# A change to a kernel

A Trainium2 kernel in raw Bass. Each change is traced through the code before it is run; then its result is given, and at the end why.

## The inputs

From the reference program:

~~~python
kernel_name = 'mk_gps_d1_gnn_r8_e2eb9b'
~~~

The reference program's inputs, by name, type and shape:

~~~text
x: float32 [6250, 256]
src: int32 [106250]
dst: int32 [106250]
edge_attr_64: float32 [106250, 64]
L0_gnn_u: float32 [64, 128]
L0_gnn_W1: float32 [448, 512]
L0_gnn_b1: float32 [512]
L0_gnn_W2: float32 [512, 256]
L0_gnn_b2: float32 [256]
L0_mix_Wq: float32 [4, 256, 256]
L0_mix_Wk: float32 [4, 256, 256]
L0_mix_Wv: float32 [4, 256, 256]
L0_mix_Wo: float32 [4, 256, 256]
L0_mix_bo: float32 [4, 256]
L0_mix_ln1_g: float32 [4, 256]
L0_mix_ln1_b: float32 [4, 256]
L0_mix_W1: float32 [4, 256, 1024]
L0_mix_b1: float32 [4, 1024]
L0_mix_W2: float32 [4, 1024, 256]
L0_mix_b2: float32 [4, 256]
L0_mix_ln2_g: float32 [4, 256]
L0_mix_ln2_b: float32 [4, 256]
L0_ffn_router_w: float32 [32, 256]
L0_ffn_router_b: float32 [32]
L0_ffn_W1: float32 [32, 256, 64]
L0_ffn_b1: float32 [32, 64]
L0_ffn_W2: float32 [32, 64, 256]
L0_ffn_b2: float32 [32, 256]
~~~

## The kernel

This version passes the check below. Parts that the changes do not touch are left out, as marked.

~~~python
from contextlib import ExitStack
import concourse.bass as bass
from concourse import mybir
F32 = mybir.dt.float32
F32R = mybir.dt.float32r
I32 = mybir.dt.int32
U32 = mybir.dt.uint32
ALU = mybir.AluOpType
ACT = mybir.ActivationFunctionType
AX = mybir.AxisListType.X
P = 125
TILES = 50
D = 256
KC = D // 128
PAIR = 2
GROUPS = TILES // PAIR
GT = PAIR * P
N = P * TILES
LAYERS = 4
HEADS = 8
DH = D // HEADS
FF = 4 * D
FC = FF // 128
EA = 64
EDGES = 106250
ECOL = EDGES // P
ROW = EA + 1
SEG = 512
SEGR = SEG // 128
ETILES = -(-EDGES // SEG)
ESEGS = ETILES + TILES - 1
CH = 17
CHUNKS = ECOL // CH
GH = 512
GHC = GH // 128
GLOB = 128
EXP = 32
EH = 64
YROW = D + 4
FSEGS = TILES + EXP - 1
EPS = 1e-5
LN_STEPS = 17
RSQRT_MAGIC = float(0x5f3759df)
RND = 8388608.0
ROWS_LN = LAYERS * KC
NROW = 4 * ROWS_LN + LAYERS * FC + GHC + 1
NCONST = 9 + 128 // DH
SCALE = DH ** -0.25
SORT_DVE = 13
SPARE = ETILES * SEG - EDGES
SPARE_P = SPARE // 2
def build(nc, x, src, edge_attr, u, gW1, gb1, gW2, gb2, Wq, Wk, Wv, Wo, bo, ln1_g, ln1_b, mW1, mb1, mW2, mb2,
          ln2_g, ln2_b, rw, rb, fW1, fb1, fW2, fb2, out):
    edges_sorted = nc.dram_tensor("edges_sorted", (ETILES * SEG, ROW), F32, kind="Internal").ap()
    tokens_sorted = nc.dram_tensor("tokens_sorted", (N, YROW), F32, kind="Internal").ap()
# ... lines 56 to 58 left out
    with ctx:
        def sb(name, shape, dt=F32, where=None):
            return (where or ctx).enter_context(nc.sbuf_tensor(name, shape, dt))
        def both(name, shape, where=None):
            return [sb(f"{name}_{n}", shape, F32R, where) for n in ("hi", "lo")]
        bank = [ctx.enter_context(nc.psum_tensor(f"bank{i}", [128, 512], F32)) for i in range(8)]
        PT, PQ, PQT, PM, PH0, PH1, PY, PS = bank
        PH = [PH0, PH1]
        res = sb("res", [P, TILES, YROW])
        ident = sb("ident", [128, 128])
# ... lines 69 to 75 left out
        ekind = sb("ekind", [128, ESEGS])
# ... lines 77 to 137 left out
        k_place.close()
        layers.close()
        gnn = ExitStack()
        agg = sb("agg", [P, TILES, ROW], F32, gnn)
        g1 = both("g1", [128, 3, GH], gnn)
        g2 = both("g2", [128, GHC, D], gnn)
        raw_g1 = sb("raw_g1", [128, 3, GH], F32, gnn)
        raw_g2 = sb("raw_g2", [128, GHC, D], F32, gnn)
        raw_gu = sb("raw_gu", [128, GH], F32, gnn)
        g1col = sb("g1col", [128, GHC], F32, gnn)
        gb2_b = sb("gb2_b", [P, D], F32, gnn)
        rows_in = [sb(f"rows_in{i}", [128, SEGR, ROW], F32, gnn) for i in range(4)]
        kb = sb("kb", [128, 2, SEGR], F32, gnn)
        oh = [sb(f"oh{i}", [128, SEGR, P], F32R, gnn) for i in range(2)]
        ehl = [sb(f"ehl{i}", [128, SEGR, 2 * EA + 2], F32R, gnn) for i in range(2)]
        x_in = sb("x_in", [P, 2, PAIR, D], F32, gnn)
        xn = sb("xn", [P, PAIR, D], F32, gnn)
        an = sb("an", [P, PAIR, EA], F32, gnn)
        crec = sb("crec", [P, 2, PAIR, 1], F32, gnn)
        cT = both("cT", [128, 3, GT], gnn)
        ghid = [sb(f"ghid{i}", [128, 2, GT], F32, gnn) for i in range(2)]
        ghh = [both(f"ghh{i}", [128, 2, GT], gnn) for i in range(2)]
# ... lines 160 to 186 left out
        def sems(names):
            return [ctx.enter_context(nc.semaphore(n)) for n in names.split()]
        src_loaded, x_loaded, rows_loaded, w_qk, w_vo, w_1, w_2 = sems("src_loaded x_loaded rows_loaded w_qk w_vo w_1 w_2")
# ... lines 190 to 193 left out
        sort_dve, r_table, pos_ready, f_posi = sems("sort_dve r_table pos_ready f_posi")
        key_staged, scattered0, scattered1, spare_rows, spare_written = sems("key_staged scattered0 scattered1 spare_rows spare_written")
# ... lines 196 to 203 left out
        b_x1, = sems("b_x1")
        b_H, b_gelu, b_hhi, b_hlo, b_Y, b_x2 = sems("b_H b_gelu b_hhi b_hlo b_Y b_x2")
        s_in0, s_in1, s_in2, s_in3, s_kb, s_oh, s_hi = sems("s_in0 s_in1 s_in2 s_in3 s_kb s_oh s_hi")
        s_lo, s_pe, s_add, s_add2, s_ones = sems("s_lo s_pe s_add s_add2 s_ones")
        gcol_pe, gcol_ready, n_in0, n_in1, n_xn, n_an, n_T = sems("gcol_pe gcol_ready n_in0 n_in1 n_xn n_an n_T")
        n_hi, n_lo, n_H, n_relu, n_hhi, n_hlo, n_Y, n_y = sems("n_hi n_lo n_H n_relu n_hhi n_hlo n_Y n_y")
        n_z, n_zT, n_zTs, n_log, n_top, rw_T, rw_ready = sems("n_z n_zT n_zTs n_log n_top rw_T rw_ready")
        f_bias, f_ones, f_scat, f_in0, f_in1, f_in2, f_z = sems("f_bias f_ones f_scat f_in0 f_in1 f_in2 f_z")
        f_T, f_zT, f_h, f_hs, f_hT, f_hTs, f_o = sems("f_T f_zT f_h f_hs f_hT f_hTs f_o")
        f_row, f_idx, f_out0, f_out1, f_out2 = sems("f_row f_idx f_out0 f_out1 f_out2")
        ATTR, SCATTERED, S_IN = [attr0, attr1], [scattered0, scattered1], [s_in0, s_in1, s_in2, s_in3]
        N_IN, F_IN, F_OUT = [n_in0, n_in1], [f_in0, f_in1, f_in2], [f_out0, f_out1, f_out2]
        def mm(o, left, right, start, stop):
            return nc.tensor.matmul(o, left, right, start=start, stop=stop, skip_group_check=True)
        def mm3(o, left, right, start, stop):
            (lh, ll), (rh, rl) = left, right
            mm(o, lh, rh, start, False)
            mm(o, lh, rl, False, False)
            return mm(o, ll, rh, False, stop)
        def counted(eng, value):
            if isinstance(value, int):
                return value
            register = eng.alloc_register()
            eng.reg_mov(register, value)
            return register
        def at(halves, *where):
            return [h[where] for h in halves]
        def pipeline(eng, depth, body):
            for i in range(depth):
                body(i, lambda d, i=i: d <= i)
            with eng.Fori(depth, GROUPS) as i:
                body(i, lambda d: True)
            for i in range(GROUPS, GROUPS + depth):
                body(i, lambda d, i=i: i - d < GROUPS)
        LN_LAST = 1 + 2 * LAYERS + 1
        def h_keys(l, g):
            return l * (3 * GROUPS) + g
        def h_attn(l, g):
            return l * (3 * GROUPS) + (g + GROUPS)
        def h_mlp(l, g):
            return l * (3 * GROUPS) + (g + 2 * GROUPS)
        def chunks(b, k=KC, n=GT):
            return b[:, 0:k * n].rearrange("p (k n) -> p k n", k=k)
        def pair(t, g, n=D):
            return t[:, bass.ds(g * PAIR, PAIR), 0:n]
        def f32(ap):
            return ap.bitcast(F32)
        block = ctx.enter_context(nc.Block())
        @block.sync
        def _(sp):
# ... lines 254 to 261 left out
            def weights(w, l, n):
                return w[bass.ds(l, 1), :, :].rearrange("l (k p) n -> p (l k) n", p=128)
# ... lines 264 to 291 left out
            for slot in range(2):
                sp.wait_ge(SCATTERED[slot], 16 * CH * (CHUNKS // 2))
            sp.wait_ge(spare_written, 16)
            def load_segment(n, slot):
                first = sp.value_load(efirst_i[0:1, bass.ds(n, 1)], min_val=0, max_val=(ETILES - 1) * SEG)
                if not (isinstance(n, int) and n < 4):
                    sp.wait_ge(s_lo, n - 3)
                    sp.wait_ge(s_kb, n - 3)
                sp.dma_start(rows_in[slot][:, :, :],
                             edges_sorted[bass.ds(first, SEG), :].rearrange("(p r) c -> p r c", r=SEGR)).then_inc(S_IN[slot], 16)
            for n in range(4):
                load_segment(n, n)
# ... lines 304 to 307 left out
            def load_x(g, slot):
                sp.dma_start(x_in[:, slot, :, :], x_rows[:, bass.ds(g * PAIR, PAIR), :]).then_inc(N_IN[slot], 16)
            load_x(0, 0)
            load_x(1, 1)
            with sp.Fori(1, GROUPS // 2) as q:
                for slot in range(2):
                    sp.wait_ge(n_y, 3 * (2 * q + (slot - 1)))
                    load_x(2 * q + slot, slot)
            sp.wait_ge(n_y, 3 * (GROUPS - 2))
            load_x(GROUPS - 1, 0)
            sp.wait_ge(n_top, 6 * GROUPS)
            for k in range(KC):
# ... lines 320 to 324 left out
            sp.wait_ge(f_scat, 16 * TILES)
            sp.wait_ge(r_table, 2)
            def load_tokens(n, slot):
                first = sp.value_load(ffirst_i[0:1, bass.ds(n, 1)], min_val=0, max_val=N - P)
                rows = tokens_sorted[bass.ds(first, P), :]
                if not isinstance(n, int):
                    used, placed = counted(sp, n - 2), counted(sp, 2 * (n - 2))
                    sp.wait_ge(f_row, used)
                    sp.wait_ge(f_idx, placed)
                sp.dma_start(yin[slot][:, :], rows).then_inc(F_IN[slot], 16)
# ... lines 335 to 340 left out
        def _(pool):
# ... lines 342 to 362 left out
            def load_attr(c, slot):
                pool.dma_start(stage[:, slot, :, 0:EA], edge_rows[:, bass.ds(c * CH, CH), :]).then_inc(ATTR[slot], 16)
            def scatter(q, slot):
                c = 2 * q + slot
                nc.gpsimd.tensor_copy(idx[:, slot, :], pos_i[:, bass.ds(c * CH, CH)]).then_inc(key_staged, 1)
                nc.gpsimd.tensor_copy(stage[:, slot, :, EA], src_f[:, bass.ds(c * CH, CH)]).then_inc(key_staged, 1)
                staged, loaded = counted(pool, 2 * c + 2), counted(pool, 16 * q + 16)
                pool.wait_ge(pos_ready, 1)
                pool.wait_ge(key_staged, staged)
                pool.wait_ge(ATTR[slot], loaded)
                for j in range(CH):
                    nc.gpsimd.indirect_dma_start(
                        out=edges_sorted, out_offset=bass.IndirectOffsetOnAxis(ap=idx[:, slot, j:j + 1], axis=0),
                        in_=stage[:, slot, j, :], in_offset=None).then_inc(SCATTERED[slot], 16)
            nc.gpsimd.memset(pos_f, 0.0).then_inc(e_acc, 1)
            def place(b, slot):
                pool.wait_ge(e_rank, b + 1)
                nc.gpsimd.tensor_tensor(krank[slot][:, :], krank[slot][:, :], kmask[slot][:, :], ALU.mult).then_inc(e_mul, 1)
                pool.wait_ge(e_acc, b + 1)
                pool.wait_ge(e_mul, b + 1)
                nc.gpsimd.tensor_tensor(pos_f, pos_f, krank[slot][:, :], ALU.add).then_inc(e_acc, 1)
            with pool.Fori(0, TILES // 2) as q:
                for slot in range(2):
                    place(2 * q + slot, slot)
            pool.wait_ge(pos_ready, 1)
            load_attr(0, 0)
            load_attr(1, 1)
            scatter(0, 0)
            scatter(0, 1)
            with pool.Fori(1, CHUNKS // 2) as q:
                for slot in range(2):
                    pool.wait_ge(SCATTERED[slot], 16 * CH * q)
                    load_attr(2 * q + slot, slot)
                for slot in range(2):
                    scatter(q, slot)
            nc.gpsimd.iota(res[:, :, D + 2], pattern=[[1, TILES]], base=0, channel_multiplier=TILES,
                           allow_small_or_imprecise_dtypes=True).then_inc(f_ones, 1)
            pool.wait_ge(f_ones, 1)
            pool.wait_ge(f_posi, 1)
            for t in range(TILES):
                nc.gpsimd.indirect_dma_start(
                    out=tokens_sorted, out_offset=bass.IndirectOffsetOnAxis(ap=fpos_i[:, t:t + 1], axis=0),
                    in_=res[:, t, :], in_offset=None).then_inc(f_scat, 16)
            def put(n, slot):
                rows, places = counted(pool, n + 1), counted(pool, 2 * n + 2)
                pool.wait_ge(f_scat, 16 * TILES)
                pool.wait_ge(f_row, rows)
                pool.wait_ge(f_idx, places)
                nc.gpsimd.indirect_dma_start(
                    out=out, out_offset=bass.IndirectOffsetOnAxis(ap=oidx[slot][:, :], axis=0),
                    in_=orow[slot][:, :], in_offset=None, bounds_check=N - 1, oob_is_err=False).then_inc(F_OUT[slot], 16)
# ... lines 414 to 416 left out
            for slot in range(3):
                pool.wait_ge(F_OUT[slot], 16 * (FSEGS // 3))
        @block.scalar
        def _(act):
            def ident_act(o, i, **kw):
                return nc.scalar.activation(o, i, ACT.Identity, **kw)
            def normalise(o, st, g, done):
                for j in range(PAIR):
                    t = g * PAIR + j
                    a = ident_act(o[:, j, :], res[:, bass.ds(t, 1), 0:D].rearrange("p a d -> p (a d)"),
                                  scale=st[:, bass.ds(t, 1), 0:1].rearrange("p a d -> p (a d)"),
                                  bias=st[:, bass.ds(t, 1), 1:2].rearrange("p a d -> p (a d)"))
                a.then_inc(done, 1)
            def split_hi(o, i, loaded, count, done):
                act.wait_ge(loaded, count)
                nc.scalar.copy(o, i).then_inc(done, 1)
# ... lines 433 to 446 left out
                def affine_of(col, n):
                    act.wait_ge(h_T, n + 1)
                    act.wait_ge(h_lo, n)
                    for k in range(KC):
                        a = ident_act(affine[:, k, :], chunks(PT)[:, k, :], scale=lcol[:, col + k:col + k + 1],
                                      bias=lcol[:, col + KC + k:col + KC + k + 1])
                    a.then_inc(h_aff, 1)
                def h_high(n, read, count):
                    act.wait_ge(h_aff, n + 1)
                    act.wait_ge(read, count)
                    nc.scalar.copy(hT[0][:, :, :], affine[:, :, :]).then_inc(h_hi, 1)
# ... lines 458 to 474 left out
                def key_exp(g, slot):
                    n = l * GROUPS + g
                    if not isinstance(g, int):
                        act.wait_ge(g_pe, n - 1)
                    normalise(xh[slot], lnst, g, g_xh)
                    act.wait_ge(g_dk, n + 1)
                    nc.scalar.activation(ek[:, slot, :, :], ek[:, slot, :, :], ACT.Exp, scale=SCALE).then_inc(g_ek, 1)
# ... lines 482 to 507 left out
                    def gelu(c):
                        if c >= 2 or live(3):
                            act.wait_ge(b_Y, 4 * n2 + c - 1)
                        act.wait_ge(b_H, 4 * n2 + c + 1)
                        for j in range(2):
                            a = nc.scalar.activation(hid[c % 2][:, j, :], chunks(PH[c % 2])[:, j, :], ACT.Gelu,
                                                     bias=lcol[:, 4 * KC + 2 * c + j:4 * KC + 2 * c + j + 1])
                        a.then_inc(b_gelu, 1)
                        act.wait_ge(b_gelu, 4 * n2 + c + 1)
                        nc.scalar.copy(hidh[c % 2][0][:, :, :], hid[c % 2][:, :, :]).then_inc(b_hhi, 1)
# ... lines 518 to 532 left out
            act.wait_ge(gw_raw, 80)
            nc.scalar.copy(g1[0][:, 0:2, :], raw_g1[:, 0:2, :]).then_inc(gw_hi, 1)
            nc.scalar.copy(g1[0][0:EA, 2, :], raw_g1[0:EA, 2, :]).then_inc(gw_hi, 1)
            nc.scalar.copy(g2[0][:, :, :], raw_g2[:, :, :]).then_inc(gw_hi, 1)
            act.wait_ge(rw_T, 1)
            nc.scalar.copy(rwT[:, :, :], chunks(PT, KC, EXP)).then_inc(rw_ready, 1)
            def seg_hi(n, slot, turn):
                act.wait_ge(S_IN[slot], 16 * turn + 16)
                if not (isinstance(n, int) and n < 2):
                    act.wait_ge(s_pe, n - 1)
                nc.scalar.copy(ehl[slot % 2][:, :, 0:EA], rows_in[slot][:, :, 0:EA]).then_inc(s_hi, 1)
            for n in range(4):
                seg_hi(n, n, 0)
            with act.Fori(1, ESEGS // 4) as q:
                for slot in range(4):
                    seg_hi(4 * q + slot, slot, q)
            seg_hi(ESEGS - 1, 0, ESEGS // 4)
            def graph(i, live):
                if live(0):
                    act.wait_ge(n_T, i)
                    for slot in range(2):
                        act.wait_ge(N_IN[slot], 16 * ((i + 2 - slot) // 2))
                    for j in range(PAIR):
                        xin = x_in[:, bass.ds(i % 2, 1), j, :].rearrange("p a d -> p (a d)")
                        t = i * PAIR + j
                        a = ident_act(xn[:, j, :], xin, scale=xst[:, bass.ds(t, 1), 0:1].rearrange("p a d -> p (a d)"),
                                      bias=xst[:, bass.ds(t, 1), 1:2].rearrange("p a d -> p (a d)"))
                    a.then_inc(n_xn, 1)
                if live(1):
                    for c in range(2):
                        act.wait_ge(n_H, 2 * (i - 1) + c + 1)
                        for j in range(2):
                            a = nc.scalar.activation(ghid[c][:, j, :], chunks(PH[c])[:, j, :], ACT.Relu,
                                                     bias=g1col[:, 2 * c + j:2 * c + j + 1])
                        a.then_inc(n_relu, 1)
                        act.wait_ge(n_relu, 2 * (i - 1) + c + 1)
                        nc.scalar.copy(ghh[c][0][:, :, :], ghid[c][:, :, :]).then_inc(n_hhi, 1)
                if live(0):
                    act.wait_ge(n_T, i + 1)
                    act.wait_ge(n_H, 2 * i)
                    nc.scalar.copy(cT[0][:, 0:2, :], chunks(PT)).then_inc(n_hi, 1)
                    nc.scalar.copy(cT[0][0:EA, 2, :], PS[0:EA, 0:GT]).then_inc(n_hi, 1)
            pipeline(act, 1, graph)
            act.wait_ge(ln_stats, LN_LAST + 1)
            def route(i, live):
                if live(0):
                    act.wait_ge(n_zT, i)
                    for j in range(PAIR):
                        row = res[:, bass.ds(i * PAIR + j, 1), :].rearrange("p a d -> p (a d)")
                        a = ident_act(zt[:, j, :], row[:, 0:D], scale=row[:, D:D + 1], bias=row[:, D + 1:D + 2])
                    a.then_inc(n_z, 1)
                if live(1):
                    act.wait_ge(n_zT, i)
                    act.wait_ge(n_log, i - 1)
                    nc.scalar.copy(zT[:, :, :], chunks(PQ)).then_inc(n_zTs, 1)
            pipeline(act, 1, route)
            def expert(n, slot, turn):
                act.wait_ge(F_IN[slot], 16 * turn + 16)
                act.wait_ge(f_T, n)
                y = yin[slot]
                ident_act(zs[:, :], y[:, 0:D], scale=y[:, D:D + 1], bias=y[:, D + 1:D + 2]).then_inc(f_z, 1)
                act.wait_ge(f_h, n + 1)
                act.wait_ge(f_hT, n)
                nc.scalar.activation(hs[:, :], PM[0:P, 0:EH], ACT.Relu).then_inc(f_hs, 1)
                act.wait_ge(f_hT, n + 1)
                act.wait_ge(f_o, n)
                nc.scalar.copy(hsT[0:EH, :], PQT[0:EH, 0:P]).then_inc(f_hTs, 1)
# ... lines 600 to 603 left out
        def _(dve):
            def moments(tiles, t):
                for j in range(PAIR):
                    nc.vector.bn_stats(bn[:, bass.ds(t + j, 1), :].rearrange("p a d -> p (a d)"), tiles[j]).then_inc(ln_st, 1)
            def rstd_all(o, seq):
                steps = [0]
                def step(instruction):
                    instruction.then_inc(ln_step, 1)
                    steps[0] += 1
                def stepped(n=None):
                    dve.wait_ge(ln_step, LN_STEPS * seq + (n or steps[0]))
                two_mean, half_diff, m2, diff2, var_sum, var = (lnt[:, r, :] for r in range(6))
                dve.wait_ge(ln_st, TILES * (seq + 1))
                step(nc.vector.tensor_tensor(two_mean, bn[:, :, 1], bn[:, :, 4], ALU.add))
                step(nc.vector.tensor_tensor(half_diff, bn[:, :, 1], bn[:, :, 4], ALU.subtract))
                step(nc.vector.tensor_tensor(m2, bn[:, :, 2], bn[:, :, 5], ALU.add))
                stepped(2)
                step(nc.vector.tensor_tensor(diff2, half_diff, half_diff, ALU.mult))
                stepped()
                step(nc.vector.scalar_tensor_tensor(out=var_sum, in0=diff2, scalar=D / 4.0, in1=m2, op0=ALU.mult, op1=ALU.add))
                stepped()
                step(nc.vector.tensor_scalar(var, var_sum, 1.0 / D, EPS, ALU.mult, ALU.add))
                stepped()
                step(nc.vector.tensor_scalar(lnt_i[:, :], var.bitcast(I32), 1, None, ALU.logical_shift_right))
                stepped()
                y = lnt[:, 6, :]
                step(nc.vector.tensor_scalar(y.bitcast(I32), lnt_i[:, :], -1.0, RSQRT_MAGIC, ALU.mult, ALU.add))
                for r in range(3):
                    vy, h, y_next = lnt[:, 7, :], lnt[:, 8, :], (lnt[:, 9, :], lnt[:, 6, :], o[:, :, 0])[r]
                    stepped()
                    step(nc.vector.tensor_tensor(vy, var, y, ALU.mult))
                    stepped()
                    step(nc.vector.scalar_tensor_tensor(out=h, in0=vy, scalar=-0.5, in1=y, op0=ALU.mult, op1=ALU.mult))
                    stepped()
                    step(nc.vector.scalar_tensor_tensor(out=y_next, in0=h, scalar=1.5, in1=y, op0=ALU.add, op1=ALU.mult))
                    y = y_next
                stepped()
                assert steps[0] == LN_STEPS
                nc.vector.scalar_tensor_tensor(out=o[:, :, 1], in0=two_mean, scalar=-0.5, in1=o[:, :, 0],
                                               op0=ALU.mult, op1=ALU.mult).then_inc(ln_stats, 1)
            def tile_rows(t, g):
                return [t[:, bass.ds(g * PAIR + j, 1), 0:D].rearrange("p a d -> p (a d)") for j in range(PAIR)]
            def split_lo(o, i, hi, count, done):
                dve.wait_ge(done[0], count)
                nc.vector.tensor_tensor(o, i, f32(hi), ALU.subtract).then_inc(done[1], 1)
# ... lines 649 to 723 left out
            def add_rows(g, what, done):
                nc.vector.tensor_tensor(pair(res, g), pair(res, g), what, ALU.add).then_inc(done, 1)
            def h_low(n):
                dve.wait_ge(h_hi, n + 1)
                nc.vector.tensor_tensor(hT[1][:, :, :], affine[:, :, :], f32(hT[0][:, :, :]), ALU.subtract).then_inc(h_lo, 1)
            def kind_mask(b, slot):
                if not (isinstance(b, int) and b < 2):
                    dve.wait_ge(e_acc, b)
                nc.vector.tensor_scalar(kmask[slot][:, :], tile_of, iota_seg[0:P, bass.ds(b, 1)], None, ALU.is_equal).then_inc(e_mask, 1)
            def kind_rank(b, slot):
                dve.wait_ge(e_mask, b + 1)
                nc.vector.tensor_tensor_scan(krank[slot][:, :], ones[0:P, 0:1].to_broadcast((P, ECOL)), kmask[slot][:, :],
                                             base[:, bass.ds(b, 1)], ALU.mult, ALU.add).then_inc(e_rank, 1)
# ... lines 737 to 746 left out
                def keys(i, live):
                    if live(1):
                        h_low(h_keys(l, i - 1))
                    if live(2):
                        n = l * GROUPS + (i - 2)
                        dve.wait_ge(a_ks, n + 1)
                        dve.wait_ge(a_max, n)
                        nc.vector.tensor_tensor(kmax[:, :, :], kmax[:, :, :], pair(ksb, i - 2), ALU.max).then_inc(a_max, 1)
# ... lines 755 to 765 left out
                def key_exp(g, slot):
                    n = l * GROUPS + g
                    if not isinstance(g, int):
                        dve.wait_ge(g_esum, n - 1)
                        dve.wait_ge(g_pe, n - 1)
                    nc.vector.tensor_tensor(ek[:, slot, :, :], pair(ksb, g), mbc[:, :].unsqueeze(1).to_broadcast((P, PAIR, D)),
                                            ALU.subtract).then_inc(g_dk, 1)
                def add_exp(g, slot):
                    n = l * GROUPS + g
                    dve.wait_ge(g_ek, n + 1)
                    dve.wait_ge(g_esum, n)
                    nc.vector.tensor_tensor(esum[:, :, :], esum[:, :, :], ek[:, slot, :, :], ALU.add).then_inc(g_esum, 1)
# ... lines 778 to 846 left out
                    def hid_lo(c):
                        dve.wait_ge(b_hhi, 4 * n2 + c + 1)
                        nc.vector.tensor_tensor(hidh[c % 2][1][:, :, :], hid[c % 2][:, :, :], f32(hidh[c % 2][0][:, :, :]),
                                                ALU.subtract).then_inc(b_hlo, 1)
# ... lines 851 to 886 left out
            dve.wait_ge(ln_stats, LN_LAST)
            nc.vector.memset(agg[:, :, :], 0.0).then_inc(s_ones, 1)
            for i in range(2):
                nc.vector.memset(f32(ehl[i][:, :, EA:EA + 2]), 1.0).then_inc(s_ones, 1)
            dve.wait_ge(gw_hi, 3)
            nc.vector.tensor_tensor(g1[1][:, 0:2, :], raw_g1[:, 0:2, :], f32(g1[0][:, 0:2, :]), ALU.subtract).then_inc(gw_lo, 1)
            nc.vector.tensor_tensor(g1[1][0:EA, 2, :], raw_g1[0:EA, 2, :], f32(g1[0][0:EA, 2, :]), ALU.subtract).then_inc(gw_lo, 1)
            nc.vector.tensor_tensor(g2[1][:, :, :], raw_g2[:, :, :], f32(g2[0][:, :, :]), ALU.subtract).then_inc(gw_lo, 1)
            dve.wait_ge(gcol_pe, 1)
            nc.vector.tensor_tensor(g1col[:, :], PS[:, 0:2 * GHC:2], cols[:, NROW - 1 - GHC:NROW - 1], ALU.add).then_inc(gcol_ready, 1)
            dve.wait_ge(s_ones, 3)
            def seg_add(n, par):
                tile = dve.value_load(ekind_i[0:1, bass.ds(n, 1)], min_val=0, max_val=TILES - 1)
                o = agg[:, bass.ds(tile, 1), :].rearrange("p a c -> p (a c)")
                ps = [PS, PM][par][0:P, 0:2 * EA + 2]
                dve.wait_ge(s_pe, n + 1)
                dve.wait_ge(s_add2, n)
                nc.vector.tensor_tensor(o, o, ps[:, 0:EA + 1], ALU.add).then_inc(s_add, 1)
                dve.wait_ge(s_add, n + 1)
                nc.vector.tensor_tensor(o[:, 0:EA], o[:, 0:EA], ps[:, EA + 2:2 * EA + 2], ALU.add).then_inc(s_add2, 1)
            def seg_prep(n, slot, turn):
                par = slot % 2
                dve.wait_ge(S_IN[slot], 16 * turn + 16)
                nc.vector.tensor_scalar(kb[:, par, :], rows_in[slot][:, :, EA], ekind[:, bass.ds(n, 1)], None,
                                        ALU.subtract).then_inc(s_kb, 1)
                dve.wait_ge(s_kb, n + 1)
                if not (isinstance(n, int) and n < 2):
                    dve.wait_ge(s_pe, n - 1)
                for j in range(SEGR):
                    a = nc.vector.tensor_scalar(oh[par][:, j, :], iota_node[:, :], kb[:, par, j:j + 1], None, ALU.is_equal)
                a.then_inc(s_oh, 1)
                dve.wait_ge(s_hi, n + 1)
                nc.vector.tensor_tensor(ehl[par][:, :, EA + 2:2 * EA + 2], rows_in[slot][:, :, 0:EA],
                                        f32(ehl[par][:, :, 0:EA]), ALU.subtract).then_inc(s_lo, 1)
            for n in range(4):
                seg_prep(n, n, 0)
                if n > 0:
                    seg_add(n - 1, (n - 1) % 2)
            with dve.Fori(1, ESEGS // 4) as q:
                for slot in range(4):
                    seg_prep(4 * q + slot, slot, q)
                    seg_add(4 * q + (slot - 1), (slot - 1) % 2)
            seg_prep(ESEGS - 1, 0, ESEGS // 4)
            seg_add(ESEGS - 2, 1)
            seg_add(ESEGS - 1, 0)
            dve.wait_ge(s_add2, ESEGS)
            def graph(i, live):
                if live(0):
                    sums = pair(agg, i, ROW)
                    dve.wait_ge(n_T, i)
                    nc.vector.tensor_scalar(crec[:, 0, :, :], sums[:, :, EA:ROW], 1.0, None, ALU.max).then_inc(n_an, 1)
                    dve.wait_ge(n_an, 3 * i + 1)
                    nc.vector.reciprocal(crec[:, 1, :, :], crec[:, 0, :, :]).then_inc(n_an, 1)
                    dve.wait_ge(n_an, 3 * i + 2)
                    nc.vector.tensor_tensor(an[:, :, :], sums[:, :, 0:EA], crec[:, 1, :, :].to_broadcast((P, PAIR, EA)), ALU.mult).then_inc(n_an, 1)
                if live(1):
                    for c in range(2):
                        dve.wait_ge(n_hhi, 2 * (i - 1) + c + 1)
                        nc.vector.tensor_tensor(ghh[c][1][:, :, :], ghid[c][:, :, :], f32(ghh[c][0][:, :, :]), ALU.subtract).then_inc(n_hlo, 1)
                if live(0):
                    dve.wait_ge(n_hi, 2 * i + 2)
                    nc.vector.tensor_tensor(cT[1][:, 0:2, :], chunks(PT), f32(cT[0][:, 0:2, :]), ALU.subtract).then_inc(n_lo, 1)
                    nc.vector.tensor_tensor(cT[1][0:EA, 2, :], PS[0:EA, 0:GT], f32(cT[0][0:EA, 2, :]), ALU.subtract).then_inc(n_lo, 1)
                if live(1):
                    g = i - 1
                    dve.wait_ge(n_Y, g + 1)
                    add_rows(g, PY[0:P, :].rearrange("p (j d) -> p j d", j=PAIR), n_y)
                    dve.wait_ge(n_y, 3 * g + 1)
                    add_rows(g, x_in[:, bass.ds(g % 2, 1), :, :].rearrange("p a j d -> p (a j) d"), n_y)
                    dve.wait_ge(n_y, 3 * g + 2)
                    add_rows(g, gb2_b[:, :].unsqueeze(1).to_broadcast((P, PAIR, D)), n_y)
                    added = counted(dve, 3 * g + 3)
                    dve.wait_ge(x_loaded, 16)
                    dve.wait_ge(n_y, added)
                    moments(tile_rows(res, g), g * PAIR)
            pipeline(dve, 1, graph)
            rstd_all(res[:, :, D:D + 2], LN_LAST)
            with dve.Fori(0, GROUPS) as g:
                dve.wait_ge(n_log, g + 1)
                dve.wait_ge(n_top, 6 * g)
                nc.vector.tensor_tensor(logit[:, :, :], PM[0:P, 0:PAIR * EXP].rearrange("p (j e) -> p j e", j=PAIR),
                                        rb_b[:, :].unsqueeze(1).to_broadcast((P, PAIR, EXP)), ALU.add).then_inc(n_top, 1)
                biased, found = counted(dve, 6 * g + 1), counted(dve, 6 * g + 3)
                dve.wait_ge(rw_raw, 32)
                dve.wait_ge(n_top, biased)
                for j in range(PAIR):
                    nc.vector.max(best[:, j, :], logit[:, j, :]).then_inc(n_top, 1)
                dve.wait_ge(rw_raw, 32)
                dve.wait_ge(n_top, found)
                for j in range(PAIR):
                    nc.vector.max_index(besti[:, j, :], best[:, j, :], logit[:, j, :]).then_inc(n_top, 1)
                dve.wait_ge(n_top, 6 * g + 5)
                nc.vector.tensor_copy(res[:, bass.ds(g * PAIR, PAIR), D + 3], besti[:, :, 0]).then_inc(n_top, 1)
            dve.wait_ge(n_top, 6 * GROUPS)
            nc.vector.tensor_copy(fexp[:, :], res[:, :, D + 3]).then_inc(e_conv, 1)
            dve.wait_ge(e_conv, 6)
            count_kinds(fexp[:, :], fscr[0][:, :], EXP, P, FSEGS, fkind, fkind_i, ffirst_i, 1)
# ... lines 984 to 1003 left out
        def _(pe):
            def transposes(o, i, n, k=KC):
                for j in range(PAIR):
                    for c in range(k):
                        a = nc.tensor.transpose(o[0:128, c, j * n:(j + 1) * n], i[:, j, c * 128:(c + 1) * 128], ident[0:n, 0:n])
                return a
# ... lines 1010 to 1024 left out
            def xhat_T(n):
                pe.wait_ge(h_xh, n + 1)
                pe.wait_ge(h_aff, n)
                transposes(chunks(PT), xh[0], P).then_inc(h_T, 1)
# ... lines 1029 to 1050 left out
                def weighted(g, slot):
                    n = l * GROUPS + g
                    pe.wait_ge(g_ek, n + 1)
                    pe.wait_ge(g_xh, n + 1)
                    for j in range(PAIR):
                        for k in range(KC):
                            a = mm(PQT[:, k * D:(k + 1) * D], xh[slot][:, j, k * 128:(k + 1) * 128], ek[:, slot, j, :],
                                   isinstance(g, int) and g == 0 and j == 0 and k == 0, False)
                    a.then_inc(g_pe, 1)
# ... lines 1060 to 1109 left out
                    def up(c):
                        if c >= 2 or live(3):
                            pe.wait_ge(b_gelu, 4 * n2 + c - 1)
                        for m in range(2):
                            for k in range(KC):
                                a = mm3(chunks(PH[c % 2])[:, m, :], at(w1, slice(None), k, slice((2 * c + m) * 128, (2 * c + m + 1) * 128)),
                                        at(hT, slice(None), k, slice(None)), k == 0, k == KC - 1)
                        a.then_inc(b_H, 1)
                    def down(c, n):
                        pe.wait_ge(b_hlo, 4 * n + c + 1)
                        for m in range(2):
                            for j in range(PAIR):
                                a = mm3(PY[0:P, j * D:(j + 1) * D], at(hidh[c % 2], slice(None), m, slice(j * P, (j + 1) * P)),
                                        at(w2, slice(None), 2 * c + m, slice(None)), c == 0 and m == 0 and j == 0, False)
                        a.then_inc(b_Y, 1)
# ... lines 1125 to 1150 left out
            pe.wait_ge(gcol_ready, 1)
            pe.wait_ge(s_ones, 3)
            def segment(n, par):
                pe.wait_ge(s_oh, n + 1)
                pe.wait_ge(s_lo, n + 1)
                if not (isinstance(n, int) and n < 2):
                    pe.wait_ge(s_add2, n - 1)
                for j in range(SEGR):
                    a = mm([PS, PM][par][0:P, 0:2 * EA + 2], oh[par][:, j, :], ehl[par][:, j, :], j == 0, j == SEGR - 1)
                a.then_inc(s_pe, 1)
            for n in range(4):
                segment(n, n % 2)
            with pe.Fori(1, ESEGS // 4) as q:
                for slot in range(4):
                    segment(4 * q + slot, slot % 2)
            segment(ESEGS - 1, 0)
            pe.wait_ge(gw_lo, 3)
            pe.wait_ge(s_add2, ESEGS)
            pe.wait_ge(rw_ready, 1)
            def graph(i, live):
                if live(0):
                    pe.wait_ge(n_xn, i + 1)
                    pe.wait_ge(n_an, 3 * i + 3)
                    pe.wait_ge(n_lo, 2 * i)
                    transposes(chunks(PT), xn, P)
                    for j in range(PAIR):
                        a = nc.tensor.transpose(PS[0:EA, j * P:(j + 1) * P], an[:, j, :], ident[0:P, 0:P])
                    a.then_inc(n_T, 1)
                if live(1):
                    g = i - 1
                    pe.wait_ge(n_lo, 2 * g + 2)
                    for c in range(2):
                        for m in range(2):
                            hc = slice((2 * c + m) * 128, (2 * c + m + 1) * 128)
                            for k in range(3):
                                rows = slice(0, 128 if k < 2 else EA)
                                a = mm3(chunks(PH[c])[:, m, :], at(g1, rows, k, hc), at(cT, rows, k, slice(None)), k == 0, k == 2)
                        a.then_inc(n_H, 1)
                    pe.wait_ge(n_y, 3 * g)
                    for c in range(2):
                        pe.wait_ge(n_hlo, 2 * g + c + 1)
                        for m in range(2):
                            for j in range(PAIR):
                                a = mm3(PY[0:P, j * D:(j + 1) * D], at(ghh[c], slice(None), m, slice(j * P, (j + 1) * P)),
                                        at(g2, slice(None), 2 * c + m, slice(None)), c == 0 and m == 0 and j == 0, False)
                    a.then_inc(n_Y, 1)
            pipeline(pe, 1, graph)
            def route(i, live):
                if live(0):
                    pe.wait_ge(n_z, i + 1)
                    pe.wait_ge(n_zTs, i)
                    transposes(chunks(PQ), zt, P).then_inc(n_zT, 1)
                if live(1):
                    g = i - 1
                    pe.wait_ge(n_zTs, g + 1)
                    pe.wait_ge(n_top, 6 * g)
                    for j in range(PAIR):
                        for k in range(KC):
                            a = mm(PM[0:P, j * EXP:(j + 1) * EXP], zT[:, k, j * P:(j + 1) * P], rwT[:, k, :], k == 0, k == KC - 1)
                    a.then_inc(n_log, 1)
# ... lines 1211 to 1237 left out
INPUTS = ["x", "src", "edge_attr_64", "L0_gnn_u", "L0_gnn_W1", "L0_gnn_b1", "L0_gnn_W2", "L0_gnn_b2", "L0_mix_Wq", "L0_mix_Wk",
# ... lines 1239 to 1241 left out
def kernel(**inputs):
# ... lines 1243 to 1247 left out
    for name in INPUTS:
        a = np.ascontiguousarray(inputs[name])
        arrays[f"in_{name}"] = a
        args.append(nc.dram_tensor(f"in_{name}", a.shape, mybir.dt.from_np(a.dtype), kind="ExternalInput").ap())
    args.append(nc.dram_tensor("nodes_out", (N, D), F32, kind="ExternalOutput").ap())
# ... lines 1253 to 1256 left out
~~~

## The check

Each version is built for the chip and then run in the instruction-level simulator with its race detector on. The run must end, and the outputs must be finite and agree with the reference within bounds. A version can fail by a data race, a semaphore race, a deadlock, NaN or inf, wrong values, a read of memory that it has not written, or a refusal by the build. The simulator fills memory that was never written with NaN and refuses most reads of bytes that still belong to an earlier tile.

## Change 1, to the kernel above

~~~diff
--- before.py
+++ after.py
@@ -138,7 +138,7 @@
         k_place.close()
         layers.close()
         gnn = ExitStack()
-        agg = sb("agg", [P, TILES, ROW], F32, gnn)
+        agg = sb("agg", [P, TILES, 2 * EA + 2], F32, gnn)
         g1 = both("g1", [128, 3, GH], gnn)
         g2 = both("g2", [128, GHC, D], gnn)
         raw_g1 = sb("raw_g1", [128, 3, GH], F32, gnn)
@@ -153,6 +153,7 @@
         x_in = sb("x_in", [P, 2, PAIR, D], F32, gnn)
         xn = sb("xn", [P, PAIR, D], F32, gnn)
         an = sb("an", [P, PAIR, EA], F32, gnn)
+        asum = sb("asum", [P, PAIR, EA], F32, gnn)
         crec = sb("crec", [P, 2, PAIR, 1], F32, gnn)
         cT = both("cT", [128, 3, GT], gnn)
         ghid = [sb(f"ghid{i}", [128, 2, GT], F32, gnn) for i in range(2)]
@@ -204,9 +205,9 @@
         b_x1, = sems("b_x1")
         b_H, b_gelu, b_hhi, b_hlo, b_Y, b_x2 = sems("b_H b_gelu b_hhi b_hlo b_Y b_x2")
         s_in0, s_in1, s_in2, s_in3, s_kb, s_oh, s_hi = sems("s_in0 s_in1 s_in2 s_in3 s_kb s_oh s_hi")
-        s_lo, s_pe, s_add, s_add2, s_ones = sems("s_lo s_pe s_add s_add2 s_ones")
+        s_lo, s_pe, s_add, s_ones = sems("s_lo s_pe s_add s_ones")
         gcol_pe, gcol_ready, n_in0, n_in1, n_xn, n_an, n_T = sems("gcol_pe gcol_ready n_in0 n_in1 n_xn n_an n_T")
-        n_hi, n_lo, n_H, n_relu, n_hhi, n_hlo, n_Y, n_y = sems("n_hi n_lo n_H n_relu n_hhi n_hlo n_Y n_y")
+        n_hi, n_lo, n_H, n_relu, n_hhi, n_hlo, n_Y, n_x, n_y = sems("n_hi n_lo n_H n_relu n_hhi n_hlo n_Y n_x n_y")
         n_z, n_zT, n_zTs, n_log, n_top, rw_T, rw_ready = sems("n_z n_zT n_zTs n_log n_top rw_T rw_ready")
         f_bias, f_ones, f_scat, f_in0, f_in1, f_in2, f_z = sems("f_bias f_ones f_scat f_in0 f_in1 f_in2 f_z")
         f_T, f_zT, f_h, f_hs, f_hT, f_hTs, f_o = sems("f_T f_zT f_h f_hs f_hT f_hTs f_o")
@@ -311,9 +312,11 @@
             load_x(1, 1)
             with sp.Fori(1, GROUPS // 2) as q:
                 for slot in range(2):
-                    sp.wait_ge(n_y, 3 * (2 * q + (slot - 1)))
+                    sp.wait_ge(n_x, 2 * (2 * q + (slot - 1)) - 1)
+                    sp.wait_ge(n_xn, 2 * q + (slot - 1))
                     load_x(2 * q + slot, slot)
-            sp.wait_ge(n_y, 3 * (GROUPS - 2))
+            sp.wait_ge(n_x, 2 * (GROUPS - 2) - 1)
+            sp.wait_ge(n_xn, GROUPS - 2)
             load_x(GROUPS - 1, 0)
             sp.wait_ge(n_top, 6 * GROUPS)
             for k in range(KC):
@@ -395,6 +398,31 @@
                     load_attr(2 * q + slot, slot)
                 for slot in range(2):
                     scatter(q, slot)
+            pool.wait_ge(r_table, 1)
+            pool.wait_ge(s_ones, 3)
+            def seg_low(n, slot, turn):
+                par = slot % 2
+                loaded, highs = counted(pool, 16 * turn + 16), counted(pool, n + 1)
+                tile = ekind[:, bass.ds(n, 1)].to_broadcast((128, SEGR))
+                if not (isinstance(n, int) and n < 2):
+                    used = counted(pool, n - 1)
+                    pool.wait_ge(spare_written, 16)
+                    pool.wait_ge(S_IN[slot], loaded)
+                    pool.wait_ge(s_oh, used)
+                else:
+                    pool.wait_ge(S_IN[slot], loaded)
+                nc.gpsimd.tensor_tensor(kb[:, par, :], rows_in[slot][:, :, EA], tile, ALU.subtract).then_inc(s_kb, 1)
+                if not (isinstance(n, int) and n < 2):
+                    pool.wait_ge(s_pe, n - 1)
+                pool.wait_ge(s_hi, highs)
+                nc.gpsimd.tensor_tensor(ehl[par][:, :, EA + 2:2 * EA + 2], rows_in[slot][:, :, 0:EA],
+                                        f32(ehl[par][:, :, 0:EA]), ALU.subtract).then_inc(s_lo, 1)
+            for n in range(4):
+                seg_low(n, n, 0)
+            with pool.Fori(1, ESEGS // 4) as q:
+                for slot in range(4):
+                    seg_low(4 * q + slot, slot, q)
+            seg_low(ESEGS - 1, 0, ESEGS // 4)
             nc.gpsimd.iota(res[:, :, D + 2], pattern=[[1, TILES]], base=0, channel_multiplier=TILES,
                            allow_small_or_imprecise_dtypes=True).then_inc(f_ones, 1)
             pool.wait_ge(f_ones, 1)
@@ -548,6 +576,20 @@
                     seg_hi(4 * q + slot, slot, q)
             seg_hi(ESEGS - 1, 0, ESEGS // 4)
             def graph(i, live):
+                if live(2):
+                    for c in range(2):
+                        act.wait_ge(n_H, 2 * (i - 2) + c + 1)
+                        if live(3):
+                            act.wait_ge(n_hlo, 2 * (i - 3) + c + 1)
+                        for j in range(2):
+                            a = nc.scalar.activation(ghid[c][:, j, :], chunks(PH[c])[:, j, :], ACT.Relu,
+                                                     bias=g1col[:, 2 * c + j:2 * c + j + 1])
+                        a.then_inc(n_relu, 1)
+                if live(1):
+                    act.wait_ge(n_T, i)
+                    act.wait_ge(n_H, 2 * (i - 1))
+                    nc.scalar.copy(cT[0][:, 0:2, :], chunks(PT)).then_inc(n_hi, 1)
+                    nc.scalar.copy(cT[0][0:EA, 2, :], PS[0:EA, 0:GT]).then_inc(n_hi, 1)
                 if live(0):
                     act.wait_ge(n_T, i)
                     for slot in range(2):
@@ -558,21 +600,13 @@
                         a = ident_act(xn[:, j, :], xin, scale=xst[:, bass.ds(t, 1), 0:1].rearrange("p a d -> p (a d)"),
                                       bias=xst[:, bass.ds(t, 1), 1:2].rearrange("p a d -> p (a d)"))
                     a.then_inc(n_xn, 1)
-                if live(1):
+                if live(2):
                     for c in range(2):
-                        act.wait_ge(n_H, 2 * (i - 1) + c + 1)
-                        for j in range(2):
-                            a = nc.scalar.activation(ghid[c][:, j, :], chunks(PH[c])[:, j, :], ACT.Relu,
-                                                     bias=g1col[:, 2 * c + j:2 * c + j + 1])
-                        a.then_inc(n_relu, 1)
-                        act.wait_ge(n_relu, 2 * (i - 1) + c + 1)
+                        act.wait_ge(n_relu, 2 * (i - 2) + c + 1)
+                        if live(3):
+                            act.wait_ge(n_Y, 2 * (i - 3) + c + 1)
                         nc.scalar.copy(ghh[c][0][:, :, :], ghid[c][:, :, :]).then_inc(n_hhi, 1)
-                if live(0):
-                    act.wait_ge(n_T, i + 1)
-                    act.wait_ge(n_H, 2 * i)
-                    nc.scalar.copy(cT[0][:, 0:2, :], chunks(PT)).then_inc(n_hi, 1)
-                    nc.scalar.copy(cT[0][0:EA, 2, :], PS[0:EA, 0:GT]).then_inc(n_hi, 1)
-            pipeline(act, 1, graph)
+            pipeline(act, 3, graph)
             act.wait_ge(ln_stats, LN_LAST + 1)
             def route(i, live):
                 if live(0):
@@ -898,68 +932,63 @@
             def seg_add(n, par):
                 tile = dve.value_load(ekind_i[0:1, bass.ds(n, 1)], min_val=0, max_val=TILES - 1)
                 o = agg[:, bass.ds(tile, 1), :].rearrange("p a c -> p (a c)")
-                ps = [PS, PM][par][0:P, 0:2 * EA + 2]
                 dve.wait_ge(s_pe, n + 1)
-                dve.wait_ge(s_add2, n)
-                nc.vector.tensor_tensor(o, o, ps[:, 0:EA + 1], ALU.add).then_inc(s_add, 1)
-                dve.wait_ge(s_add, n + 1)
-                nc.vector.tensor_tensor(o[:, 0:EA], o[:, 0:EA], ps[:, EA + 2:2 * EA + 2], ALU.add).then_inc(s_add2, 1)
-            def seg_prep(n, slot, turn):
+                dve.wait_ge(s_add, n)
+                nc.vector.tensor_tensor(o, o, [PS, PM][par][0:P, 0:2 * EA + 2], ALU.add).then_inc(s_add, 1)
+            def seg_prep(n, slot):
                 par = slot % 2
-                dve.wait_ge(S_IN[slot], 16 * turn + 16)
-                nc.vector.tensor_scalar(kb[:, par, :], rows_in[slot][:, :, EA], ekind[:, bass.ds(n, 1)], None,
-                                        ALU.subtract).then_inc(s_kb, 1)
                 dve.wait_ge(s_kb, n + 1)
                 if not (isinstance(n, int) and n < 2):
                     dve.wait_ge(s_pe, n - 1)
                 for j in range(SEGR):
                     a = nc.vector.tensor_scalar(oh[par][:, j, :], iota_node[:, :], kb[:, par, j:j + 1], None, ALU.is_equal)
                 a.then_inc(s_oh, 1)
-                dve.wait_ge(s_hi, n + 1)
-                nc.vector.tensor_tensor(ehl[par][:, :, EA + 2:2 * EA + 2], rows_in[slot][:, :, 0:EA],
-                                        f32(ehl[par][:, :, 0:EA]), ALU.subtract).then_inc(s_lo, 1)
             for n in range(4):
-                seg_prep(n, n, 0)
+                seg_prep(n, n)
                 if n > 0:
                     seg_add(n - 1, (n - 1) % 2)
             with dve.Fori(1, ESEGS // 4) as q:
                 for slot in range(4):
-                    seg_prep(4 * q + slot, slot, q)
+                    seg_prep(4 * q + slot, slot)
                     seg_add(4 * q + (slot - 1), (slot - 1) % 2)
-            seg_prep(ESEGS - 1, 0, ESEGS // 4)
+            seg_prep(ESEGS - 1, 0)
             seg_add(ESEGS - 2, 1)
             seg_add(ESEGS - 1, 0)
-            dve.wait_ge(s_add2, ESEGS)
+            dve.wait_ge(s_add, ESEGS)
             def graph(i, live):
+                if live(4):
+                    g = i - 4
+                    dve.wait_ge(n_x, 2 * g + 2)
+                    dve.wait_ge(n_Y, 2 * g + 2)
+                    add_rows(g, PY[0:P, :].rearrange("p (j d) -> p j d", j=PAIR), n_y)
                 if live(0):
-                    sums = pair(agg, i, ROW)
+                    for slot in range(2):
+                        dve.wait_ge(N_IN[slot], 16 * ((i + 2 - slot) // 2))
+                    add_rows(i, x_in[:, bass.ds(i % 2, 1), :, :].rearrange("p a j d -> p (a j) d"), n_x)
+                    sums = pair(agg, i, 2 * EA + 2)
+                    nc.vector.tensor_scalar(crec[:, 0, :, :], sums[:, :, EA:EA + 1], 1.0, None, ALU.max).then_inc(n_an, 1)
+                    nc.vector.tensor_tensor(asum[:, :, :], sums[:, :, 0:EA], sums[:, :, EA + 2:2 * EA + 2], ALU.add).then_inc(n_an, 1)
+                    dve.wait_ge(n_an, 4 * i + 1)
+                    nc.vector.reciprocal(crec[:, 1, :, :], crec[:, 0, :, :]).then_inc(n_an, 1)
+                    dve.wait_ge(n_an, 4 * i + 3)
                     dve.wait_ge(n_T, i)
-                    nc.vector.tensor_scalar(crec[:, 0, :, :], sums[:, :, EA:ROW], 1.0, None, ALU.max).then_inc(n_an, 1)
-                    dve.wait_ge(n_an, 3 * i + 1)
-                    nc.vector.reciprocal(crec[:, 1, :, :], crec[:, 0, :, :]).then_inc(n_an, 1)
-                    dve.wait_ge(n_an, 3 * i + 2)
-                    nc.vector.tensor_tensor(an[:, :, :], sums[:, :, 0:EA], crec[:, 1, :, :].to_broadcast((P, PAIR, EA)), ALU.mult).then_inc(n_an, 1)
+                    nc.vector.tensor_tensor(an[:, :, :], asum[:, :, :], crec[:, 1, :, :].to_broadcast((P, PAIR, EA)), ALU.mult).then_inc(n_an, 1)
+                    dve.wait_ge(n_x, 2 * i + 1)
+                    add_rows(i, gb2_b[:, :].unsqueeze(1).to_broadcast((P, PAIR, D)), n_x)
+                if live(4):
+                    added = counted(dve, i - 3)
+                    dve.wait_ge(x_loaded, 16)
+                    dve.wait_ge(n_y, added)
+                    moments(tile_rows(res, i - 4), (i - 4) * PAIR)
                 if live(1):
-                    for c in range(2):
-                        dve.wait_ge(n_hhi, 2 * (i - 1) + c + 1)
-                        nc.vector.tensor_tensor(ghh[c][1][:, :, :], ghid[c][:, :, :], f32(ghh[c][0][:, :, :]), ALU.subtract).then_inc(n_hlo, 1)
-                if live(0):
-                    dve.wait_ge(n_hi, 2 * i + 2)
+                    dve.wait_ge(n_hi, 2 * i)
                     nc.vector.tensor_tensor(cT[1][:, 0:2, :], chunks(PT), f32(cT[0][:, 0:2, :]), ALU.subtract).then_inc(n_lo, 1)
                     nc.vector.tensor_tensor(cT[1][0:EA, 2, :], PS[0:EA, 0:GT], f32(cT[0][0:EA, 2, :]), ALU.subtract).then_inc(n_lo, 1)
-                if live(1):
-                    g = i - 1
-                    dve.wait_ge(n_Y, g + 1)
-                    add_rows(g, PY[0:P, :].rearrange("p (j d) -> p j d", j=PAIR), n_y)
-                    dve.wait_ge(n_y, 3 * g + 1)
-                    add_rows(g, x_in[:, bass.ds(g % 2, 1), :, :].rearrange("p a j d -> p (a j) d"), n_y)
-                    dve.wait_ge(n_y, 3 * g + 2)
-                    add_rows(g, gb2_b[:, :].unsqueeze(1).to_broadcast((P, PAIR, D)), n_y)
-                    added = counted(dve, 3 * g + 3)
-                    dve.wait_ge(x_loaded, 16)
-                    dve.wait_ge(n_y, added)
-                    moments(tile_rows(res, g), g * PAIR)
-            pipeline(dve, 1, graph)
+                if live(2):
+                    for c in range(2):
+                        dve.wait_ge(n_hhi, 2 * (i - 2) + c + 1)
+                        nc.vector.tensor_tensor(ghh[c][1][:, :, :], ghid[c][:, :, :], f32(ghh[c][0][:, :, :]), ALU.subtract).then_inc(n_hlo, 1)
+            pipeline(dve, 4, graph)
             rstd_all(res[:, :, D:D + 2], LN_LAST)
             with dve.Fori(0, GROUPS) as g:
                 dve.wait_ge(n_log, g + 1)
@@ -1154,7 +1183,7 @@
                 pe.wait_ge(s_oh, n + 1)
                 pe.wait_ge(s_lo, n + 1)
                 if not (isinstance(n, int) and n < 2):
-                    pe.wait_ge(s_add2, n - 1)
+                    pe.wait_ge(s_add, n - 1)
                 for j in range(SEGR):
                     a = mm([PS, PM][par][0:P, 0:2 * EA + 2], oh[par][:, j, :], ehl[par][:, j, :], j == 0, j == SEGR - 1)
                 a.then_inc(s_pe, 1)
@@ -1165,36 +1194,40 @@
                     segment(4 * q + slot, slot % 2)
             segment(ESEGS - 1, 0)
             pe.wait_ge(gw_lo, 3)
-            pe.wait_ge(s_add2, ESEGS)
+            pe.wait_ge(s_add, ESEGS)
             pe.wait_ge(rw_ready, 1)
             def graph(i, live):
-                if live(0):
-                    pe.wait_ge(n_xn, i + 1)
-                    pe.wait_ge(n_an, 3 * i + 3)
-                    pe.wait_ge(n_lo, 2 * i)
-                    transposes(chunks(PT), xn, P)
-                    for j in range(PAIR):
-                        a = nc.tensor.transpose(PS[0:EA, j * P:(j + 1) * P], an[:, j, :], ident[0:P, 0:P])
-                    a.then_inc(n_T, 1)
-                if live(1):
-                    g = i - 1
+                if live(2):
+                    g = i - 2
                     pe.wait_ge(n_lo, 2 * g + 2)
                     for c in range(2):
+                        if live(3):
+                            pe.wait_ge(n_relu, 2 * g + c - 1)
                         for m in range(2):
                             hc = slice((2 * c + m) * 128, (2 * c + m + 1) * 128)
                             for k in range(3):
                                 rows = slice(0, 128 if k < 2 else EA)
                                 a = mm3(chunks(PH[c])[:, m, :], at(g1, rows, k, hc), at(cT, rows, k, slice(None)), k == 0, k == 2)
                         a.then_inc(n_H, 1)
-                    pe.wait_ge(n_y, 3 * g)
+                if live(1):
+                    pe.wait_ge(n_xn, i)
+                    pe.wait_ge(n_an, 4 * i)
+                    pe.wait_ge(n_lo, 2 * i - 2)
+                    transposes(chunks(PT), xn, P)
+                    for j in range(PAIR):
+                        a = nc.tensor.transpose(PS[0:EA, j * P:(j + 1) * P], an[:, j, :], ident[0:P, 0:P])
+                    a.then_inc(n_T, 1)
+                if live(3):
+                    g = i - 3
+                    pe.wait_ge(n_y, g)
                     for c in range(2):
                         pe.wait_ge(n_hlo, 2 * g + c + 1)
                         for m in range(2):
                             for j in range(PAIR):
                                 a = mm3(PY[0:P, j * D:(j + 1) * D], at(ghh[c], slice(None), m, slice(j * P, (j + 1) * P)),
                                         at(g2, slice(None), 2 * c + m, slice(None)), c == 0 and m == 0 and j == 0, False)
-                    a.then_inc(n_Y, 1)
-            pipeline(pe, 1, graph)
+                        a.then_inc(n_Y, 1)
+            pipeline(pe, 3, graph)
             def route(i, live):
                 if live(0):
                     pe.wait_ge(n_z, i + 1)
~~~

### Trace

1. The hunks, in order.
- `agg` widens from 65 to 130 columns; new `asum` [125, 2, 64].
- `s_add2` removed, `n_x` added.
- Sync: `load_x` waits on `n_x` and `n_xn` instead of `n_y`.
- Pool: new `seg_low` writes `kb` and the low half of `ehl`; counts `s_kb`, `s_lo`.
- Scalar `graph`: depth 3; relu, `cT[0]` copy, `xn`, `ghh[c][0]` copy.
- Vector: one add in `seg_add`; `seg_prep` keeps only `oh`; `graph` depth 4, `n_an` 4 per group, `n_x` 2, `n_y` 1.
- Tensor: `s_add` waits; `graph` depth 3, `n_Y` 2 per group.

2. Space. `agg` grows by 50×65×4 = 13000 bytes and `asum` adds 512. The other allocations are left out, so no total can be formed. Tensors of the `gnn` stack are allocated after `layers.close()`, so a wider `agg` moves them over other bytes of the layer phase.

3. Pool operands. `kb`, `rows_in`, `ekind`, `ehl` are all `sb` tensors, none in PSUM. `ehl` is F32R as an output of GpSimd; the Trainium skill does not say whether that is refused. ESEGS = 208+49 = 257; segments 0..3, 4..255, 256 give 257 calls, as on the other engines.

4. `kb`. Is `kb[:, par]` of n written while the vector engine reads n-2? `pool.wait_ge(s_oh, used)` needs n-1 increments, segments 0..n-2. For n=2 that is 1, segment 0; for n=256 it is 255. `s_oh` fires on the last of four `is_equal`. The reader waits `s_kb` n+1. `ekind` is read after `pool.wait_ge(r_table, 1)`; the line that increments `r_table` is left out.

5. `ehl` low half. Write of n against the matmuls of n-2: `pool.wait_ge(s_pe, n - 1)`. Read of the high half: `s_hi` n+1. The matmul waits `s_lo` n+1. Reload of `rows_in[slot]`: `s_lo` and `s_kb` at n-3 cover segment n-4, and `s_lo` implies `s_hi`. First writes come after `s_ones` 3, which follows `ln_stats` LN_LAST. Cycle test: `seg_low(2)` needs `s_oh` 1 (needs `s_kb` 1) and `s_pe` 1 (needs `s_oh` 1, `s_lo` 1), all from n=0. No cycle.

6. `seg_add`. Columns 0:64 high, 64:66 ones, 66:130 low, all written in `ehl`, and `agg` is zeroed in full by the memset. `s_add` n orders consecutive adds to one tile. PS/PM reuse: `pe.wait_ge(s_add, n - 1)`. `asum` = high + low, count at column 64: the same sum as before. The PT read for `rwT` and the last adds still precede the tensor `graph` through `rw_ready` and `s_add` ESEGS.

7. `x_in`. Group g = 2q+slot overwrites g-2. The vector read of g-2 is `n_x` increment 2(g-2)+1 = 2g-3; the wait is 2(g-1)-1 = 2g-3. The scalar read gives `n_xn` g-1, and the wait is g-1. The loop runs g = 2..23. The last load is g = 24, slot 0, over group 22. Its waits are `n_x` 45 and `n_xn` 23, which equal 2·24-3 and 24-1. Correct. `N_IN` waits: i=0 needs 16 on slot 0 and 0 on slot 1; i=24 needs 208 and 192, matching 13 and 12 loads. Could the next load on a slot be in flight at a wait? At i, the other slot is waited at the count for group i-1, while the load for i+1 may be running. That is a count passed earlier. Load i+2 waits on both readers of i.

8. Trip coverage. With depth 3, scalar trips run 0..27, and `live(2)` covers groups 0..24 at i = 2..26. At i=2 `live(3)` is false, which skips waits for group -1. Tensor trips: transposes i=1..25, H i=2..26, Y i=3..27. Vector at depth 4: PY add i=4..28. Totals: `n_T` 25, `n_H` 50, `n_Y` 50, `n_y` 25.

9. PT, PS, `xn`, `an`. Tensor trip i transposes group i-1 after `n_xn` i, `n_an` 4i and `n_lo` 2i-2. That last count is both vector reads of group i-2, which waited `n_hi` 2(i-1), both scalar reads. The scalar copy at i waits `n_T` i, and the vector read waits `n_hi` 2i, so the engines never share the bank. Rewrites of `xn` and `an` for group i wait `n_T` i.

10. `cT`. The high copy of group i-1 waits `n_H` 2(i-1), all of H for group i-2. The low write follows through `n_hi`. H(g) waits `n_lo` 2g+2.

11. PH, `ghid`, `ghh`. H(g, c) waits `n_relu` 2g+c-1 = 2(g-1)+c+1, the relu of (g-1, c). Relu(g, c) waits `n_H` 2g+c+1. It overwrites `ghid[c]` after `n_hlo` 2(g-1)+c+1, which implies the scalar copy of g-1 through `n_hhi`. The copy into `ghh[c][0]` waits `n_Y` 2(g-1)+c+1, matching the increment now inside the `c` loop; the low write follows through `n_hhi`. Y waits `n_hlo` 2g+c+1.

12. PY and `res`. Y(g) waits `n_y` g, the add of g-1. The add of g waits `n_Y` 2g+2 and `n_x` 2g+2. The bias add waits `n_x` 2i+1, and `moments` waits `n_y` i-3 = g+1. The first flag falls on the first matmul of the group only, as before the change.

13. Vector neighbours across trips: `crec` and `asum`. The removed order had `dve.wait_ge(n_T, i)` before the write of `crec[:, 0]`; it now stands only before the `an` write. At trip i, `crec[:, 0]` and `asum` are overwritten, having been read at trip i-1 by the reciprocal (`n_an` 4i-1) and the multiply (4i). What orders them? The reciprocal was waited at `n_an` 4(i-1)+3, so `crec[:, 0]` is safe. For `asum` and `crec[:, 1]`, the reader is the multiply, increment 4i. The reciprocal's wait on 4i+1 covers `crec[:, 1]`. For `asum`, trip i-1 ended with waits: `n_hi` 2(i-1) implies `n_T` i-1 and `n_an` 4(i-1), one group short. `n_hhi` for group i-3 was issued on the scalar engine at trip i-1, after `n_T` i-1, giving the same count. At trip 1 nothing from trip 0 is waited except `n_an` 3 and `n_x` 1.

14. So the `asum` write at i=1 follows the multiply's read at i=0 with no semaphore chain. The waits in between are `n_x` 1, an increment issued before the multiply, and `N_IN`. The slot-1 wait at i=1 is group 1's load, issued unconditionally. For i≥2 the load of group i waits `n_x` 2i-3, the x add of trip i-2, also too early. For i≥4, `n_Y` for group i-4 reaches only `n_an` 4(i-2), and `n_y` precedes the multiply of trip i-1 in issue order. The Trainium skill, "PSUM — Partial Sum Buffer", gives this queue as strict FIFO, which is issue order. "VectorE: DVE Perf Modes" treats same-engine read-after-write as needing a semaphore, and notes one intervening op removes it; for write-after-read the Trainium skill does not say. The old `n_T` i wait implied `n_an` 3i and covered every such scratch rewrite; for `asum` no line does.

15. Deadlock test at a middle trip. Tensor trip i needs `n_lo` from vector i-1, `n_xn` and `n_relu` from scalar i-1, `n_an` from vector i-1, `n_y` i-3 from the start of vector i, and `n_hlo` from vector i-1. The start of vector i needs `n_Y` from tensor i-1. The scalar copy at i needs `n_Y` from tensor i. No cycle forms.

16. Weighing. Counts, banks and values hold, and no deadlock is found. One access pair is left unordered by any semaphore on every schedule: the `asum` write at trip 1 against the multiply's read at trip 0, on one engine with two instructions between. Possible but unshown: space, and the F32R output on GpSimd. The forecast is a data race on `asum`, with a pass if same-engine write-after-read is accepted in queue order.

Verdict before the run: it fails with a data race (chance of passing: 42 in 100).

### Result

The version failed with a data race.

~~~text
RaceCondition: Single-core race (core 0)
WRITE(asum) without proper synchronization with prior op READ(asum) which is DVE instruction #4123, but this WRITE is only synchronized with DVE instructions through #4122.
Prior Instruction I-4070 : DVE TensorTensor wait:S[n_T]>=0 out=[dt.float32@an_set:[[128, 125], [1, 128]]] in=[dt.float32@asum_set:[[128, 125], [1, 128]], dt.float32@crec_set+2:[[4, 125], [1, 2], [0, 64]]] op=AluOpType.mult  update:S[n_an]++1
Current Instruction I-4077 : DVE TensorTensor out=[dt.float32@asum_set:[[128, 125], [1, 128]]] in=[dt.float32@agg_set+260:[[6500, 125], [130, 2], [1, 64]], dt.float32@agg_set+326:[[6500, 125], [130, 2], [1, 64]]] op=AluOpType.add  update:S[n_an]++1
~~~

## Trying a fix

Steps 13 and 14 found this fault: the `asum` multiply, I-4070, DVE #4123, is the unordered READ, and the next trip's `asum` add, I-4077, is the WRITE, synchronized only through #4122. The add needs `n_an` at least 4i first; the printed wait for 4i+1 supplies it.

~~~diff
--- before.py
+++ after.py
@@ -968,6 +968,6 @@
                     sums = pair(agg, i, 2 * EA + 2)
                     nc.vector.tensor_scalar(crec[:, 0, :, :], sums[:, :, EA:EA + 1], 1.0, None, ALU.max).then_inc(n_an, 1)
+                    dve.wait_ge(n_an, 4 * i + 1)
                     nc.vector.tensor_tensor(asum[:, :, :], sums[:, :, 0:EA], sums[:, :, EA + 2:2 * EA + 2], ALU.add).then_inc(n_an, 1)
-                    dve.wait_ge(n_an, 4 * i + 1)
                     nc.vector.reciprocal(crec[:, 1, :, :], crec[:, 0, :, :]).then_inc(n_an, 1)
                     dve.wait_ge(n_an, 4 * i + 3)
~~~

The wait for 4i+1 counts the previous multiply's increment 4i, so the `asum` add follows its last reader. The first `n_an` increment of the trip comes from the `crec` maximum, issued before the wait, so nothing blocks, and the total stays four per group. The reciprocal still follows the maximum. No space or semaphore is added. What remains is a second race in later trips or in left-out lines, which the stop at trip 1 could hide. Chance of passing: 86 in 100.

The patched version passed the check.

The run confirms that the swap orders the `asum` rewrite behind its last reader and that no further fault shows in the simulator; the patched version was not run on a chip. It cures the fault and keeps all of change 1, but the `asum` add now also waits for the `crec` maximum, which it does not read. A wait for `n_an` 4i directly before the add would also serve.

## Why change 1 failed

The rule comes from the message: a vector compute instruction that overwrites a buffer it does not itself read, as the `asum` add does, must be synchronized with an earlier vector compute instruction's read of it, and queue order does not count. The original kernel had no `asum`; its `dve.wait_ge(n_T, i)` stood first and implied `n_an` 3i. The Trainium skill, "VectorE: DVE Perf Modes", measures stale same-engine read-after-write; harm on a chip from this write-after-read is unsettled (not run).

The trace in hindsight. Steps 13 and 14 decided it: no wait reaches `n_an` 4i before the `asum` write, first at trip 1.

Step 16 is false in "two instructions between": three lie there, the `gb2_b` add, the `x_in` add and the `max` into `crec[:, 0, :, :]`. Step 14 is false in "reaches only `n_an` 4(i-2)": Y of group i-4 runs in tensor trip i-1, after that trip's `pe.wait_ge(n_an, 4 * i)`, so it reaches 4(i-1). That is still one group short, so the step's conclusion stands.

The message settles the doubt in steps 14 and 16: the checker rejects this same-engine write-after-read, held by queue order alone. The patched version keeps the wider `agg` and the GpSimd write into `ehl`, so the doubts on space and F32R were not faults for the build or the simulator. The run of the patched version named no second fault. Steps 2 and 4 rested on left-out lines: the other allocations and the increment of `r_table`.

To carry over. When a pipeline is reordered and a wait moves down past a scratch write, or a single scratch buffer is added, check that each trip's write is preceded by a wait reaching the previous trip's last reader of that buffer, on the same engine too.
